# A change to a kernel

A Trainium2 kernel in raw Bass. Each change is traced through the code before it is run; then its result is given, and at the end why.

## The inputs

From the reference program:

~~~python
kernel_name = 'mk_xattn_ffn_d1_seqx_r2_4e8f8d'
~~~

The reference program's inputs, by name, type and shape:

~~~text
x: float32 [2, 2048, 512]
ctx_1024: float32 [2, 77, 512]
L0_xattn_Wq: float32 [512, 512]
L0_xattn_bq: float32 [512]
L0_xattn_Wk: float32 [512, 512]
L0_xattn_bk: float32 [512]
L0_xattn_Wv: float32 [512, 512]
L0_xattn_bv: float32 [512]
L0_xattn_Wo: float32 [512, 512]
L0_xattn_bo: float32 [512]
L0_ffn_clip_x: float32 [1]
L0_ffn_clip_down: float32 [1]
L0_ffn_w_gate: float32 [1408, 512]
L0_ffn_w_up: float32 [1408, 512]
L0_ffn_w_down: float32 [512, 1408]
~~~

## The kernel

This version passes the check below. Parts that the changes do not touch are left out, as marked.

~~~python
from contextlib import ExitStack
import concourse.bass as bass
from concourse import mybir
F32, F32R, BF16 = mybir.dt.float32, mybir.dt.float32r, mybir.dt.bfloat16
ALU, ACT, AX = mybir.AluOpType, mybir.ActivationFunctionType, mybir.AxisListType
P = 128
B, N, C = 2, 2048, 512
KEYS = 77
HEADS, HD = 16, 32
I = 1408
TILE = 512
TILES = B * N // TILE
SUBS = TILE // P
KT = C // P
GH = P // HD
GK = GH * KEYS
IT = I // P
SCALE = float(HD) ** -0.5
EPS = 1e-5
ROUND = 1.5 * 2.0 ** 23
QMAX = 127.0
REDUCE_MAX = bass.bass_isa.ReduceOp.max
SLOTS = 6
PIECES = [(0, 1), (1, 3), (3, 6), (6, 9), (9, IT)]
SECOND_HALF = [("Q", 0), ("T", 0), ("Q", 1), ("A", 0), ("T", 1), ("Q", 2), ("A", 1), ("T", 2), ("Q", 3), ("A", 2),
               ("T", 3), ("A", 3)]
TAKEN = [("Q", 0), ("T", 0), ("Q", 1), ("T", 1), ("A", 0), ("Q", 2), ("T", 2), ("A", 1), ("Q", 3), ("A", 2),
         ("T", 3), ("A", 3)]
LN2_AT = {("T", 0): "M", ("A", 0): "01", ("A", 1): "23", ("A", 2): "R"}
COUNT = dict(
    ln1_stats=SUBS, ln1_mean=SUBS, ln1_var=1, ln1_rstd=1, ln1_out=SUBS,
    xT=KT, x_lead=KT, x_trail=KT, q_proj=KT, q_lead=KT, q_trail=KT,
    scores=2 * SUBS, row_max=2 * SUBS, neg_max=2 * SUBS, exps=2 * SUBS, row_sum=SUBS, inv_sum=2 * SUBS, probs=2 * SUBS,
    pT=2 * KT, pT_copy0=KT, pT_copy1=KT, attn=2 * KT, o_lead=KT, o_trail=KT, res_bias=1,
    o_proj=SUBS, x1=SUBS, ln2_stats=SUBS, ln2_mean=SUBS, ln2_keep=1, ln2_var=1, ln2_rstd=1, neg_mean=1,
    abs_dev=SUBS, ln2_max=SUBS, rstd_keep=1, dev_scaled=1,
    max_run=1, norm2=SUBS, magic2=2, int2=1, clip2=1, xq_T=2, xq_copy=2,
    gate_up=IT, silu=IT, h=IT, h_max=IT, h_run=1,
    magic3=len(PIECES), int3=len(PIECES), clip3=len(PIECES), down=SUBS, scaled=SUBS, summed=SUBS,
)
def build(nc, x, ctxT, WqT, WkT, WvT, WoT, bq, bk, bv, bo, clip_x, clip_down, w_gate, w_up, w_down, out):
    x1_dram = nc.dram_tensor("x1_dram", (TILES, P, SUBS, C), F32, kind="Internal").ap()
    h_dram = nc.dram_tensor("h_dram", (TILES - SLOTS, P, IT, TILE), F32, kind="Internal").ap()
    swd_dram = nc.dram_tensor("swd_dram", (P, KT), F32, kind="Internal").ap()
    x_v = x.rearrange("b (n p s) c -> n b p s c", p=P, s=SUBS)
    out_v = out.rearrange("b (n p s) c -> n b p s c", p=P, s=SUBS)
    top = ExitStack()
    with top:
        sems = {}
        def sem(name):
            if name not in sems:
                sems[name] = top.enter_context(nc.semaphore(name))
            return sems[name]
        def after(eng, step, t, k=None):
            if isinstance(t, int) and t < 0:
                return
            n = COUNT[step]
            eng.wait_ge(sem(step), n * t + (n if k is None else k + 1))
        def done(ins, step):
            ins.then_inc(sem(step), 1)
        def landed(eng, name, n):
            if isinstance(n, int) and n <= 0:
                return
            eng.wait_ge(sem(name), 16 * n)
        def sb(stack, name, shape, dt):
            return stack.enter_context(nc.sbuf_tensor(name, shape, dt))
        wguT = sb(top, "wguT", [P, KT, 2 * I], BF16)
        wdT = sb(top, "wdT", [P, IT, C], BF16)
        ident = sb(top, "ident", [P, P], F32)
        ident_b = sb(top, "ident_b", [P, P], BF16)
        sgu = sb(top, "sgu", [P, 2 * IT], F32)
        sgu_x = sb(top, "sgu_x", [P, 2 * IT], F32)
        swd = sb(top, "swd", [P, KT], F32)
        mv2 = sb(top, "mv2", [P, TILES, SUBS, 2], F32)
        rstd2 = sb(top, "rstd2", [P, TILES, SUBS], F32)
        amax = sb(top, "amax", [P, 2, SUBS], F32)
        hmax = sb(top, "hmax", [P, 2, IT], F32)
        cst = sb(top, "cst", [P, 16], F32)
        half = sb(top, "half", [P, SUBS], F32)
        ps = top.enter_context(nc.psum_tensor("ps", [P, 8, 512], F32))
        s1 = ExitStack()
        top.enter_context(s1)
        xin = sb(s1, "xin", [P, 2, SUBS, C], F32)
        res = sb(s1, "res", [P, 2, SUBS, C], F32)
        xT = sb(s1, "xT", [P, 2, KT, TILE], F32R)
        qT = sb(s1, "qT", [P, 2, KT, TILE], F32R)
        oT = sb(s1, "oT", [P, 2, KT, TILE], F32R)
        wq = sb(s1, "wq", [P, 2, KT, C], F32R)
        wo = sb(s1, "wo", [P, 2, KT, C], F32R)
        kbd = sb(s1, "kbd", [P, B, 2, KT, GK], F32R)
        v_sb = sb(s1, "v_sb", [KEYS, B, C], F32)
        pr = sb(s1, "pr", [P, SUBS, HEADS * KEYS], F32)
        pT = sb(s1, "pT", [KEYS, GH, TILE], F32)
        bo_b = sb(s1, "bo_b", [P, C], F32)
        dev = sb(s1, "dev", [P, 2, C], F32)
        neg_mean = sb(s1, "neg_mean", [P, SUBS], F32)
        stats = sb(s1, "stats", [P, SUBS, 6], F32)
        stats2 = sb(s1, "stats2", [P, SUBS, 6], F32)
        mv1 = sb(s1, "mv1", [P, SUBS, 2], F32)
# ... lines 100 to 128 left out
        MAGIC, CX, CD, EX, ED, SX, INVX, SH, INVH, MX, MXA, MH, MHA, SPARE, NMAGIC, SPARE_ACT = range(16)
        def col(c):
            return cst[:, c:c + 1]
        ctx_sb = res[:, 1, :, :].rearrange("p s c -> p (s c)")[:, 0:KT * B * KEYS].rearrange("p (k n) -> p k n", k=KT)
        wk_raw, wv_raw = xin[:, 0, :, :], xin[:, 1, :, :]
        NGU, NW = 2 * IT, 2 * IT + KT
        BATCHES = [(s * IT + a, min(4, IT - a)) for s in range(2) for a in range(0, IT, 4)]
        D_STAGE = [pr[:, :, :].rearrange("p s n -> p (s n)")[:, r * I:(r + 1) * I] for r in range(KT - 1)]
        D_STAGE.append(res[:, 1, :, :].rearrange("p s c -> p (s c)")[:, KT * B * KEYS:KT * B * KEYS + I])
        block = top.enter_context(nc.Block())
        def pairs(eng, body):
            body(0, True, False)
            with eng.Fori(1, TILES // 2 - 1) as i:
                body(i, False, False)
            body(TILES // 2 - 1, False, True)
        def pick(ap, i):
            if isinstance(i, int):
                return ap[i]
            return ap[bass.ds(i, 1)].squeeze(0)
        def number(eng, t):
            return t if isinstance(t, int) else eng.snap(t)
        def x_bank(t, k):
            return ps[:, k % 2 if isinstance(t, int) and t == 0 else 0, :]
        def o_bank(t, k):
            return ps[:, k % 2 if isinstance(t, int) and t == TILES - 1 else 1, :]
        def pick_slot(t):
            return hs[:, t, :, :] if isinstance(t, int) else hs[:, bass.ds(t, 1), :, :].squeeze(1)
        GU_BANK = [1 if n == 2 * IT - 1 else n % 3 for n in range(2 * IT)]
        GU_AGO = [next(d for d in range(1, 2 * IT) if GU_BANK[n - d] == GU_BANK[n]) for n in range(2 * IT)]
        def stage(j):
            if j >= NGU:
                return D_STAGE[j - NGU]
            n = max(m for m, (a, _) in enumerate(BATCHES) if a <= j)
            return gu_stage[:, n, j - BATCHES[n][0], :]
        def w_bank(j):
            if j < NGU:
                return ps[:, 4 + j % 4, :]
            first = 2 + 3 * (j % 2)
            return ps[:, first:first + 3, :].rearrange("p b n -> p (b n)")[:, 0:I]
        def w_rounded(eng, j):
            if j < NGU:
                eng.wait_ge(sem("w_int_pool"), j + 1)
            elif j % 2:
                eng.wait_ge(sem("w_int_pool"), NGU + (j - NGU) // 2 + 1)
            else:
                eng.wait_ge(sem("w_int_act"), (j - NGU) // 2 + 1)
        def w_copied(eng, j):
            if j < 0:
                return
            if j < NGU:
                eng.wait_ge(sem("w_copy_act"), j + 1)
            elif j % 2:
                eng.wait_ge(sem("w_copy_dve"), (j - NGU) // 2 + 1)
            else:
                eng.wait_ge(sem("w_copy_act"), NGU + (j - NGU) // 2 + 1)
        W_READY = [sum(1 for a, _ in BATCHES if a <= j) + max(0, j - NGU + 1) for j in range(NW)]
        def w_layout(j):
            if j < NGU:
                return wguT[:, :, j * P:(j + 1) * P], w_bank(j).rearrange("p (k n) -> p k n", n=P)
            return wdT[:, :, (j - NGU) * P:(j - NGU + 1) * P], w_bank(j).rearrange("p (i n) -> p i n", n=P)
        @block.sync
        def _(sp):
# ... lines 191 to 194 left out
            def load_gu(n):
                a, m = BATCHES[n]
                w, row = (w_gate, a * P) if a < IT else (w_up, (a - IT) * P)
                sp.dma_start(gu_stage[:, n, 0:m, :], w[row:row + m * P, :].rearrange("(u p) c -> p u c", p=P))\
                  .then_inc(sem(f"ld_gu{n}"), 16)
# ... lines 200 to 219 left out
            def store_x1(t, par):
                row = number(sp, t)
                after(sp, "x1", t)
                sp.dma_start(pick(x1_dram, row), res[:, par, :, :]).then_inc(sem(f"st_x1{par}"), 16)
            def body(i, first, last):
                for par in range(2):
# ... lines 226 to 236 left out
                    if last and par:
                        after(sp, "xT", TILES - 1)
                        for q in range(2):
                            landed(sp, f"st_x1{q}", 1)
# ... lines 241 to 243 left out
            pairs(sp, body)
            store_x1(TILES - 1, 1)
            for par in range(2):
                landed(sp, f"st_x1{par}", TILES // 2)
            sp.wait_ge(sem("scale_x"), 2)
            sp.dma_start(sw_pk[:, :], swd_dram.rearrange("p k -> (p k)").partition_broadcast(P))\
              .then_inc(sem("ld_sw"), 16)
            with sp.Fori(0, TILES // 2 - 1) as i:
                for par in range(2):
                    ahead = number(sp, i * 2 + 2 + par)
                    after(sp, "int2", i * 2 + par)
                    sp.dma_start(x1in[:, par, :, :], pick(x1_dram, ahead)).then_inc(sem(f"ld_y{par}"), 16)
            for t in range(SLOTS, TILES):
                for it in range(IT):
                    after(sp, "h", t, it)
                    n = (t - SLOTS) * IT + it
                    sp.dma_start(h_dram[t - SLOTS, :, it, :], hst[:, n % 2, :]).then_inc(sem(f"st_h{n % 2}"), 16)
            for par in range(2):
                after(sp, "int2", TILES - 2 + par)
                sp.dma_start(x1in[:, par, :, :], x1_dram[par]).then_inc(sem(f"ld_z{par}"), 16)
            spilled = (TILES - SLOTS) * IT
            landed(sp, "st_h0", (spilled + 1) // 2)
            landed(sp, "st_h1", spilled // 2)
# ... lines 267 to 284 left out
            pairs(sp, out_body)
            landed(sp, "st_o0", TILES // 2)
            landed(sp, "st_o1", TILES // 2 - 1)
            landed(sp, "st_last", SUBS)
        @block.gpsimd
        def _(pool):
# ... lines 291 to 305 left out
            def w_round(j):
                pool.wait_ge(sem("w_inv"), W_READY[j])
                w = stage(j)
                pool.tensor_scalar(w, w, winv[:, j:j + 1], ROUND, ALU.mult, ALU.add).then_inc(sem("w_int_pool"), 1)
            def ln1(t):
                after(pool, "ln1_var", t)
                after(pool, "ln1_out", t - 1)
                done(pool.tensor_tensor(rstd1[:, :], var1[:, :], half[:, :], ALU.pow), "ln1_rstd")
            def ln2_(t):
                after(pool, "ln2_var", t)
                after(pool, "dev_scaled", t - 1)
                done(pool.tensor_tensor(rs2[:, :], var2[:, :], half[:, :], ALU.pow), "ln2_rstd")
            def tile(t, par, nth, first, last):
                landed(pool, f"ld_r{par}", nth)
                done(pool.tensor_tensor(res[:, par, :, :], res[:, par, :, :],
                                        bo_b[:, :].unsqueeze(1).to_broadcast([P, SUBS, C]), ALU.add), "res_bias")
                for k in range(SUBS):
                    for hf in range(2):
                        after(pool, "inv_sum", t, 2 * k + hf)
                        heads = slice(2 * GH * hf, 2 * GH * (hf + 1))
                        rows = pr[:, k, :].rearrange("p (h n) -> p h n", n=KEYS)[:, heads]
                        done(pool.tensor_tensor(rows, rows,
                                                inv[:, k, heads].unsqueeze(2).to_broadcast([P, 2 * GH, KEYS]),
                                                ALU.mult), "probs")
                if not last:
                    ln1(t + 2)
                if not (first and par == 0):
                    ln2_(t - 1)
            def w_trail(m):
                raw, w = ((wk_raw, wq), (wv_raw, wo))[m]
                pool.wait_ge(sem("w_lead"), m + 1)
                pool.tensor_tensor(w[:, 1, :, :], raw, w[:, 0, :, :].bitcast(F32), ALU.subtract)\
                    .then_inc(sem("w_split"), 1)
            for n, (a, m) in enumerate(BATCHES):
                for j in range(a, a + m):
                    w_round(j)
# ... lines 342 to 347 left out
            def body(i, first, last):
                for par in range(2):
                    tile(i * 2 + par, par, i + 1, first, last)
            pairs(pool, body)
            ln2_(TILES - 1)
            pool.wait_ge(sem("amax"), 1)
            pool.partition_all_reduce(col(MXA), col(MX), P, REDUCE_MAX).then_inc(sem("amax_all"), 1)
            pool.wait_ge(sem("hmax"), 1)
            pool.partition_all_reduce(col(MHA), col(MH), P, REDUCE_MAX).then_inc(sem("hmax_all"), 1)
            def out_body(i, first, last):
                for par in range(2):
                    t = i * 2 + par
                    landed(pool, f"ld_z{par}", i + 1)
                    for k in range(SUBS):
                        after(pool, "scaled", t, k)
                        row = x1in[:, par, k, :]
                        done(pool.tensor_tensor(row, row, sg[:, k % 2, :], ALU.add), "summed")
            pairs(pool, out_body)
        @block.scalar
        def _(act):
            def w_round(j):
                act.wait_ge(sem("w_inv"), W_READY[j])
                w = stage(j)
                act.activation(w, w, ACT.Identity, bias=col(MAGIC), scale=winv[:, j:j + 1])\
                   .then_inc(sem("w_int_act"), 1)
            def w_copy(j):
                act.wait_ge(sem("w_T"), j + 1)
                dst, src = w_layout(j)
                act.activation(dst, src, ACT.Identity, bias=col(NMAGIC)).then_inc(sem("w_copy_act"), 1)
            def w_lead(m):
                raw, w = ((wk_raw, wq), (wv_raw, wo))[m]
                act.wait_ge(sem("ld_wq" if m == 0 else "ld_wo"), 16)
                act.activation(w[:, 0, :, :], raw, ACT.Copy).then_inc(sem("w_lead"), 1)
            act.wait_ge(sem("kbd0"), 1)
            act.wait_ge(sem("ld_bk"), 16)
            for g in range(KT):
                act.wait_ge(sem("k_proj"), g + 1)
                for b in range(B):
                    for j in range(GH):
                        rows = slice(HD * j, HD * (j + 1))
                        act.activation(kbd[rows, b, 0, g, j * KEYS:(j + 1) * KEYS],
                                       ps[rows, g, b * KEYS:(b + 1) * KEYS], ACT.Identity,
                                       bias=bqk[rows, 1, g:g + 1]).then_inc(sem("k_lead"), 1)
            w_lead(0)
            act.wait_ge(sem("magic"), 2)
            for j in range(NGU):
                w_copy(j)
                if j == 3:
                    w_lead(1)
            act.wait_ge(sem("ld_bq"), 16)
            def x_lead(t, k):
                after(act, "xT", t, k)
                after(act, "q_proj", t - 1)
                done(act.activation(xT[:, 0, k, :], x_bank(t, k), ACT.Copy), "x_lead")
            def q_lead(t, g):
                after(act, "q_proj", t, g)
                after(act, "scores", t - 1)
                done(act.activation(qT[:, 0, g, :], ps[:, g % 2, :], ACT.Identity, bias=bqk[:, 0, g:g + 1]), "q_lead")
            def exps(t, k, hf):
                if k == 0 and hf == 0:
                    after(act, "inv_sum", t - 1)
                after(act, "neg_max", t, 2 * k + hf)
                for h in range(2 * GH * hf, 2 * GH * (hf + 1)):
                    src = ps[:, 2 + h // GH, (h % GH) * KEYS:(h % GH + 1) * KEYS]
                    sums = dict(accum_out=sm[:, k, h:h + 1]) if hf == 0 else {}
                    m = act.activation(pr[:, k, h * KEYS:(h + 1) * KEYS], src, ACT.Exp, bias=nmx[:, k, h:h + 1],
                                       scale=SCALE, **sums)
                done(m, "exps")
            def pT_copy0(t, g):
                after(act, "pT", t, 2 * g)
                if g:
                    after(act, "attn", t, 2 * (g - 1))
                else:
                    after(act, "attn", t - 1)
                done(act.activation(pT[:, 0:2, :], ps[0:KEYS, 2:4, :], ACT.Copy), "pT_copy0")
            def abs_dev(t, par, k):
                after(act, "neg_mean", t)
                if k >= 2:
                    after(act, "ln2_max", t, k - 2)
                else:
                    after(act, "ln2_max", t - 1, k + 2)
                done(act.activation(dev[:, k % 2, :], res[:, par, k, :], ACT.Abs, bias=neg_mean[:, k:k + 1]),
                     "abs_dev")
            def o_lead(t, g):
                after(act, "attn", t, 2 * g + 1)
                if g == 0:
                    after(act, "o_proj", t - 1)
                done(act.activation(oT[:, 0, g, :], ps[:, 6 + g % 2, :], ACT.Copy), "o_lead")
            def tile(t, par, first, last):
                for k in range(SUBS):
                    if not last and k == SUBS - 1:
                        x_lead(t + 1, k)
                    exps(t, k, 0)
                    if not last and k < SUBS - 1:
                        x_lead(t + 1, k)
                    exps(t, k, 1)
                for s in TAKEN:
                    if s[0] == "Q" and not last:
                        q_lead(t + 1, s[1])
                    if s[0] == "T":
                        pT_copy0(t, s[1])
                    if s[0] == "A":
                        o_lead(t, s[1])
                    ln2_step = LN2_AT.get(s, "") if not first else ""
                    for k in range(SUBS):
                        if str(k) in ln2_step:
                            abs_dev(t - 1, 1 - par, k)
            w_round(NGU)
            for k in range(KT):
                x_lead(0, k)
            w_round(NGU + 2)
            for g in range(KT):
                q_lead(0, g)
                if g == 1:
                    w_copy(NGU)
            w_copy(NGU + 2)
            act.wait_ge(sem("ld_cx"), 16)
            act.activation(col(EX), col(CX), ACT.Exp, scale=-1.0).then_inc(sem("e_clip"), 1)
            act.wait_ge(sem("ld_cd"), 16)
            act.activation(col(ED), col(CD), ACT.Exp, scale=-1.0).then_inc(sem("e_clip"), 1)
            def body(i, first, last):
                tile(i * 2, 0, first, False)
                tile(i * 2 + 1, 1, False, last)
            pairs(act, body)
            act.activation(col(SPARE_ACT), col(MAGIC), ACT.Silu)
            act.wait_ge(sem("scale_x"), 2)
            def first_magic2():
                for k in range(SUBS):
                    after(act, "norm2", 0, k)
                    row = x1in[:, 0, k, :]
                    done(act.activation(row, row, ACT.Identity, bias=col(MAGIC), scale=col(INVX)),
                         "magic2" if k >= 2 else "first_magic2")
            def magic2(t, par, hf):
                after(act, "norm2", t, 2 * hf + 1)
                rows = x1in[:, par, 2 * hf:2 * hf + 2, :]
                done(act.activation(rows, rows, ACT.Identity, bias=col(MAGIC), scale=col(INVX)), "magic2")
            def xq_copy(t, par, b):
                after(act, "xq_T", t, b)
                after(act, "gate_up", t - 2)
                src = ps[:, 6 + b, :].bitcast(BF16).rearrange("p (k n) -> p k n", k=2)
                done(act.activation(xqT[:, par, 2 * b:2 * b + 2, :], src, ACT.Copy), "xq_copy")
            first_magic2()
            xq_copy(0, 0, 0)
            xq_copy(0, 0, 1)
            def gate_body(i, first, last):
                for par in range(2):
                    t = i * 2 + par
                    for it in range(IT):
                        n = par * IT + it
                        after(act, "gate_up", t, it)
                        if it >= 2:
                            after(act, "h", t, it - 2)
                        else:
                            after(act, "h", t - 1, IT + it - 2)
                        done(act.activation(sg[:, n % 2, :], ps[:, 2 * GU_BANK[n], :], ACT.Silu,
                                            scale=sgu_x[:, it:it + 1]), "silu")
                        if not (last and par) and it in (2, 3):
                            magic2(t + 1, 1 - par, it - 2)
                        if not (last and par) and it in (8, 9):
                            xq_copy(t + 1, 1 - par, it - 8)
            pairs(act, gate_body)
            act.wait_ge(sem("scale_h"), 1)
            def out_body(i, first, last):
                for par in range(2):
                    t = i * 2 + par
                    for m, (a, b) in enumerate(PIECES):
                        if last and m == 0:
                            landed(act, f"ld_h{par}", 1)
                        blk = (hs[:, par, a:b, :] if last else pick_slot(t)[:, a:b, :])
                        done(act.activation(blk, blk, ACT.Identity, bias=col(MAGIC), scale=col(INVH)), "magic3")
            pairs(act, out_body)
        @block.vector
        def _(dve):
            links = [0]
            def link(ins):
                links[0] += 1
                ins.then_inc(sem("dve_link"), 1)
                dve.wait_ge(sem("dve_link"), links[0])
            def carry():
                dve.memset(col(SPARE), 0.0)
# ... lines 528 to 531 left out
            def w_max(a, m, rows):
                link(dve.tensor_reduce(wamax[:, a:a + m], rows, AX.X, ALU.max, apply_absolute_value=True))
                link(dve.reciprocal(winv[:, a:a + m], wamax[:, a:a + m]))
                dve.tensor_scalar(winv[:, a:a + m], winv[:, a:a + m], QMAX, None, ALU.mult).then_inc(sem("w_inv"), 1)
            def w_max_gu(n):
                dve.wait_ge(sem(f"ld_gu{n}"), 16)
                w_max(*BATCHES[n], gu_stage[:, n, 0:BATCHES[n][1], :])
            def w_max_d(r):
                dve.wait_ge(sem(f"ld_d{r}"), 16)
                w_max(NGU + r, 1, D_STAGE[r])
            def w_copy(j):
                dve.wait_ge(sem("w_T"), j + 1)
                dst, src = w_layout(j)
                dve.tensor_scalar(dst, src, ROUND, None, ALU.subtract).then_inc(sem("w_copy_dve"), 1)
# ... lines 546 to 566 left out
            def ln1_stats(t, par, nth, k):
                if k == 0:
                    landed(dve, f"ld_x{par}", nth)
                    after(dve, "ln1_mean", t - 1)
                done(dve.bn_stats(stats[:, k, :], xin[:, par, k, :]), "ln1_stats")
            def ln1_mean(t):
                after(dve, "ln1_out", t - 1)
                after(dve, "ln1_stats", t)
                carry()
                for k in range(SUBS):
                    done(dve.bn_aggr(mv1[:, k, :], stats[:, k, :]), "ln1_mean")
                after(dve, "ln1_mean", t)
                after(dve, "ln1_rstd", t - 1)
                done(dve.tensor_scalar(var1[:, :], mv1[:, :, 1], EPS, None, ALU.add), "ln1_var")
            def ln1(t, par, nth):
                for k in range(SUBS):
                    ln1_stats(t, par, nth, k)
                ln1_mean(t)
            def ln1_out(t, par):
                after(dve, "ln1_rstd", t)
                for k in range(SUBS):
                    row = xin[:, par, k, :]
                    done(dve.tensor_scalar(row, row, mv1[:, k, 0:1], rstd1[:, k:k + 1], ALU.subtract, ALU.mult),
                         "ln1_out")
            def x_trail(t, k):
                after(dve, "x_lead", t, k)
                done(dve.tensor_tensor(xT[:, 1, k, :], x_bank(t, k), xT[:, 0, k, :].bitcast(F32), ALU.subtract),
                     "x_trail")
            def q_trail(t, g):
                after(dve, "q_lead", t, g)
                done(dve.scalar_tensor_tensor(qT[:, 1, g, :], ps[:, g % 2, :], bqk[:, 0, g:g + 1],
                                              qT[:, 0, g, :].bitcast(F32), ALU.add, ALU.subtract), "q_trail")
            def row_max(t, k, hf):
                after(dve, "scores", t, 2 * k + hf)
                heads = slice(2 * GH * hf, 2 * GH * (hf + 1))
                src = ps[:, 2 + 2 * hf:4 + 2 * hf, 0:GK].rearrange("p g (h n) -> p g h n", n=KEYS)
                if k == 0 and hf == 0:
                    after(dve, "neg_max", t - 1)
                done(dve.tensor_reduce(mx[:, k, heads], src, AX.X, ALU.max), "row_max")
                after(dve, "row_max", t, 2 * k + hf)
                if k == 0 and hf == 0:
                    after(dve, "exps", t - 1)
                done(dve.tensor_scalar(nmx[:, k, heads], mx[:, k, heads], -SCALE, None, ALU.mult), "neg_max")
            def inv_sum(t, k, hf):
                after(dve, "exps", t, 2 * k + hf)
                heads = slice(2 * GH * hf, 2 * GH * (hf + 1))
                if hf:
                    done(dve.tensor_reduce(sm[:, k, heads], pr[:, k, :].rearrange("p (h n) -> p h n", n=KEYS)[:, heads],
                                           AX.X, ALU.add), "row_sum")
                    after(dve, "row_sum", t, k)
                if k == 0 and hf == 0:
                    after(dve, "probs", t - 1)
                done(dve.reciprocal(inv[:, k, heads], sm[:, k, heads]), "inv_sum")
            def pT_copy1(t, g):
                after(dve, "pT", t, 2 * g + 1)
                if g:
                    after(dve, "attn", t, 2 * (g - 1) + 1)
                else:
                    after(dve, "attn", t - 1)
                done(dve.tensor_scalar(pT[:, 2:4, :], ps[0:KEYS, 4:6, :], 1.0, None, ALU.mult), "pT_copy1")
            def o_trail(t, g):
                after(dve, "o_lead", t, g)
                done(dve.tensor_tensor(oT[:, 1, g, :], ps[:, 6 + g % 2, :], oT[:, 0, g, :].bitcast(F32),
                                       ALU.subtract), "o_trail")
            def x1(t, par, k):
                after(dve, "o_proj", t, k)
                after(dve, "res_bias", t)
                done(dve.tensor_tensor(res[:, par, k, :], o_bank(t, k), res[:, par, k, :], ALU.add), "x1")
            def ln2_stats(t, par):
                after(dve, "x1", t)
                for k in range(SUBS):
                    done(dve.bn_stats(stats2[:, k, :], res[:, par, k, :]), "ln2_stats")
                after(dve, "ln2_var", t - 1)
                after(dve, "ln2_stats", t)
                carry()
                for k in range(SUBS):
                    done(dve.bn_aggr(mvt[:, k, :], stats2[:, k, :]), "ln2_mean")
                after(dve, "ln2_mean", t)
                after(dve, "abs_dev", t - 1)
                done(dve.tensor_scalar(neg_mean[:, :], mvt[:, :, 0], -1.0, None, ALU.mult), "neg_mean")
                done(dve.tensor_scalar(pick_tile(mv2, t), mvt[:, :, :], 1.0, None, ALU.mult), "ln2_keep")
                after(dve, "ln2_rstd", t - 1)
                done(dve.tensor_scalar(var2[:, :], mvt[:, :, 1], EPS, None, ALU.add), "ln2_var")
            def pick_tile(buf, t):
                return buf[:, t] if isinstance(t, int) else buf[:, bass.ds(t, 1)].squeeze(1)
            def ln2_max(t, k):
                after(dve, "abs_dev", t, k)
                if k == 0:
                    after(dve, "max_run", t - 1)
                done(dve.tensor_reduce(amax[:, 0, k:k + 1], dev[:, k % 2, :], AX.X, ALU.max), "ln2_max")
            def ln2_run(t):
                after(dve, "ln2_rstd", t)
                done(dve.tensor_scalar(pick_tile(rstd2, t), rs2[:, :], 1.0, None, ALU.mult), "rstd_keep")
                after(dve, "ln2_max", t)
                done(dve.tensor_tensor(amax[:, 0, :], amax[:, 0, :], rs2[:, :], ALU.mult), "dev_scaled")
                after(dve, "dev_scaled", t)
                done(dve.tensor_tensor(amax[:, 1, :], amax[:, 1, :], amax[:, 0, :], ALU.max), "max_run")
            def norm2(t, par, nth, subs=range(SUBS)):
                landed(dve, f"ld_y{par}", nth)
                for k in subs:
                    row = x1in[:, par, k, :]
                    done(dve.tensor_scalar(row, row, pick_tile(mv2, t)[:, k, 0:1], pick_tile(rstd2, t)[:, k:k + 1],
                                           ALU.subtract, ALU.mult), "norm2")
            def tile(t, par, nth2, first, last):
                for k in range(SUBS):
                    row_max(t, k, 0)
                    if k:
                        inv_sum(t, k - 1, 1)
                    if nth2 is not None:
                        ln1_stats(t + 2, par, nth2, k)
                    if not last and k == SUBS - 1:
                        x_trail(t + 1, k)
                    if not (first and par == 0):
                        x1(t - 1, 1 - par, k)
                    row_max(t, k, 1)
                    if not last and k < SUBS - 1:
                        x_trail(t + 1, k)
                    inv_sum(t, k, 0)
                inv_sum(t, SUBS - 1, 1)
                if nth2 is not None:
                    ln1_mean(t + 2)
                for s in TAKEN:
                    if s[0] == "Q" and not last:
                        q_trail(t + 1, s[1])
                    if s[0] == "T":
                        pT_copy1(t, s[1])
                    if s[0] == "A":
                        o_trail(t, s[1])
                    ln2_step = LN2_AT.get(s, "") if not (first and par == 0) else ""
                    if "M" in ln2_step:
                        ln2_stats(t - 1, 1 - par)
                    for k in range(SUBS):
                        if str(k) in ln2_step:
                            ln2_max(t - 1, k)
                    if "R" in ln2_step:
                        ln2_run(t - 1)
                    if last and s == ("T", 3):
                        norm2(0, 0, 1)
                    if s == ("T", 3) and nth2 is not None:
                        ln1_out(t + 2, par)
            ln1(0, 0, 1)
            ln1_out(0, 0)
            for k in range(KT):
                x_trail(0, k)
            w_max_d(2)
            w_max_d(3)
            dve.tensor_scalar(sgu[:, :], wamax[:, 0:NGU], 1.0 / QMAX, None, ALU.mult).then_inc(sem("w_scale"), 1)
            dve.tensor_scalar(swd[:, :], wamax[:, NGU:NW], 1.0 / QMAX, None, ALU.mult).then_inc(sem("w_scale"), 1)
            for g in range(KT):
                q_trail(0, g)
                if g == 0:
                    ln1(1, 1, 1)
                if g == 2:
                    w_copy(NGU + 1)
            ln1_out(1, 1)
            w_copy(NGU + 3)
            def body(i, first, last):
                for par in range(2):
                    tile(i * 2 + par, par, None if last else i + 2, first, last and par == 1)
            pairs(dve, body)
            dve.wait_ge(sem("e_clip"), 2)
            for e in (EX, ED):
                link(dve.tensor_scalar(col(e), col(e), 1.0, None, ALU.add))
                link(dve.reciprocal(col(e), col(e)))
            t = TILES - 1
            after(dve, "max_run", t - 1)
            after(dve, "dev_scaled", t - 1)
            for k in range(SUBS):
                x1(t, 1, k)
                after(dve, "x1", t, k)
                done(dve.bn_stats(stats2[:, k, :], res[:, 1, k, :]), "ln2_stats")
                after(dve, "ln2_stats", t, k)
                done(dve.bn_aggr(mvt[:, k, :], stats2[:, k, :]), "ln2_mean")
                after(dve, "ln2_mean", t, k)
                if k == SUBS - 1:
                    done(dve.tensor_scalar(var2[:, :], mvt[:, :, 1], EPS, None, ALU.add), "ln2_var")
                if k >= 2:
                    after(dve, "ln2_max", t, k - 2)
                dve.tensor_scalar(dev[:, k % 2, :], res[:, 1, k, :], mvt[:, k, 0:1], None, ALU.subtract)\
                   .then_inc(sem("last_dev"), 1)
                dve.wait_ge(sem("last_dev"), k + 1)
                done(dve.tensor_reduce(amax[:, 0, k:k + 1], dev[:, k % 2, :], AX.X, ALU.max,
                                       apply_absolute_value=True), "ln2_max")
            ln2_run(t)
            after(dve, "max_run", t)
            dve.tensor_reduce(col(MX), amax[:, 1, :], AX.X, ALU.max).then_inc(sem("amax"), 1)
            done(dve.tensor_scalar(mv2[:, t], mvt[:, :, :], 1.0, None, ALU.mult), "ln2_keep")
            dve.wait_ge(sem("amax_all"), 1)
            link(dve.tensor_scalar(col(SX), col(MXA), col(EX), 1.0 / QMAX, ALU.mult, ALU.mult))
            dve.reciprocal(col(INVX), col(SX)).then_inc(sem("scale_x"), 1)
            dve.tensor_scalar(sgu_x[:, :], sgu[:, :], col(SX), None, ALU.mult).then_inc(sem("scale_x"), 1)
            def first_round2(par):
                for k in range(SUBS):
                    last_k = k == SUBS - 1
                    dve.wait_ge(sem("magic2" if k >= 2 else "first_magic2"), k % 2 + 1)
                    ins = dve.tensor_scalar(xq[:, k, :], x1in[:, par, k, :], ROUND, QMAX, ALU.subtract, ALU.min)
                    if last_k:
                        done(ins, "int2")
                        after(dve, "int2", 0)
                    else:
                        link(ins)
                    done(dve.tensor_scalar(xq[:, k, :], xq[:, k, :], -QMAX - 1.0, None, ALU.max),
                         "clip2" if last_k else "first_clip2")
            def int2(t, par):
                after(dve, "magic2", t)
                after(dve, "xq_T", t - 1)
                done(dve.tensor_scalar(xq[:, :, :], x1in[:, par, :, :], ROUND, QMAX, ALU.subtract, ALU.min), "int2")
            def clip2(t):
                after(dve, "int2", t)
                done(dve.tensor_scalar(xq[:, :, :], xq[:, :, :], -QMAX - 1.0, None, ALU.max), "clip2")
            dve.wait_ge(sem("scale_x"), 2)
            first_round2(0)
            for par in range(2):
                landed(dve, f"st_x1{par}", TILES // 2)
            def gate_body(i, first, last):
                for par in range(2):
# ... lines 783 to 817 left out
            pairs(dve, gate_body)
            after(dve, "h_run", TILES - 1)
            dve.tensor_reduce(col(MH), hmax[:, 1, :], AX.X, ALU.max).then_inc(sem("hmax"), 1)
            dve.wait_ge(sem("hmax_all"), 1)
# ... lines 822 to 826 left out
            def round3(t, par, m, last):
                a, b = PIECES[m]
                after(dve, "magic3", t, m)
                if m == 0:
                    after(dve, "down", t - 2)
                src = hs[:, par, a:b, :] if last else pick_slot(t)[:, a:b, :]
                blk = hq[:, par, a:b, :]
                done(dve.tensor_scalar(blk, src, ROUND, QMAX, ALU.subtract, ALU.min), "int3")
                after(dve, "int3", t, m)
                done(dve.tensor_scalar(blk, blk, -QMAX - 1.0, None, ALU.max), "clip3")
            def scaled(t, par, k):
                after(dve, "down", t, k)
                if k >= 2:
                    after(dve, "summed", t, k - 2)
                else:
                    after(dve, "summed", t - 1, k + 2)
                done(dve.tensor_tensor(sg[:, k % 2, :], ps[:, 4 * par + k, :], sw_b[:, :], ALU.mult), "scaled")
            def out_body(i, first, last):
                for par in range(2):
                    t = i * 2 + par
                    for m in range(len(PIECES)):
                        round3(t, par, m, last)
                        if m and not (first and par == 0) and not (last and par):
                            scaled(t - 1, 1 - par, m - 1)
                    if last and par:
                        for k in range(SUBS):
                            scaled(t - 1, 1 - par, k)
            pairs(dve, out_body)
            for k in range(SUBS):
                scaled(TILES - 1, 1, k)
        @block.tensor
        def _(pe):
# ... lines 859 to 874 left out
            def w_T(j):
                w_rounded(pe, j)
                if j < NGU:
                    w_copied(pe, j - 4)
                elif j < NGU + 2:
                    pe.wait_ge(sem("k_trail"), KT * B * GH)
                    w_copied(pe, NGU - 1)
                else:
                    w_copied(pe, j - 2)
                w, dst = stage(j), w_bank(j)
                for k in range(w.shape[1] // P):
                    m = pe.transpose(dst[:, k * P:(k + 1) * P], w[:, k * P:(k + 1) * P], ident[:, :])
                m.then_inc(sem("w_T"), 1)
            for j in range(NGU):
                w_T(j)
            def products(dst, n, stationary, moving):
                for s, (a, b) in enumerate(((0, 0), (1, 0), (0, 1))):
                    for k in range(n):
                        m = pe.matmul(dst, stationary(a, k), moving(b, k), start=(s == 0 and k == 0),
                                      stop=(s == 2 and k == n - 1))
                return m
            def x_T(t, par, k):
                after(pe, "ln1_out", t)
                alone = isinstance(t, int) and t == 0
                if k > alone:
                    after(pe, "x_trail", t, k - 1 - alone)
                elif not alone:
                    after(pe, "q_trail", t - 1, 2)
                for s in range(SUBS):
                    m = pe.transpose(x_bank(t, k)[:, s * P:(s + 1) * P], xin[:, par, s, k * P:(k + 1) * P], ident[:, :])
                done(m, "xT")
            def q_proj(t, g):
                if g == 0:
                    after(pe, "x_trail", t)
                elif g == 1:
                    after(pe, "x1", t - 2)
                else:
                    after(pe, "q_trail", t, g - 2)
                done(products(ps[:, g % 2, :], KT,
                              lambda a, k: wq[:, a, k, g * P:(g + 1) * P], lambda b, k: xT[:, b, k, :]), "q_proj")
            def scores(t, par, k, hf):
                for g in (2 * hf, 2 * hf + 1):
                    if g == 2 * hf:
                        if k:
                            after(pe, "exps", t, 2 * (k - 1) + hf)
                        else:
                            after(pe, "q_trail", t)
                            after(pe, f"pT_copy{hf}", t - 1)
                    m = products(ps[:, 2 + g, 0:GK], 1,
                                 lambda a, _: qT[:, a, g, k * P:(k + 1) * P], lambda b, _: kbd[:, par, b, g, :])
                done(m, "scores")
            def p_T(t, g):
                after(pe, "probs", t, 2 * (SUBS - 1) + g // 2)
                for hf in range(2):
                    if g:
                        after(pe, f"pT_copy{hf}", t, g - 1)
                    else:
                        after(pe, "exps", t, 2 * (SUBS - 1) + hf)
                    for j in (2 * hf, 2 * hf + 1):
                        h = g * GH + j
                        for k in range(SUBS):
                            m = pe.transpose(ps[0:KEYS, 2 + j, k * P:(k + 1) * P], pr[:, k, h * KEYS:(h + 1) * KEYS],
                                             ident[:, :])
                    done(m, "pT")
            def attn(t, par, g):
                after(pe, "pT_copy0", t, g)
                after(pe, "pT_copy1", t, g)
                if g >= 2:
                    after(pe, "o_trail", t, g - 2)
                else:
                    after(pe, "o_trail", t - 1, g + 2)
                for j in range(GH):
                    h = g * GH + j
                    m = pe.matmul(ps[HD * j:HD * (j + 1), 6 + g % 2, :], v_sb[:, par, h * HD:(h + 1) * HD],
                                  pT[:, j, :], start=True, stop=True)
                    if j % 2:
                        done(m, "attn")
            def o_proj(t, k):
                alone = isinstance(t, int) and t == TILES - 1
                if k > alone:
                    after(pe, "x1", t, k - 1 - alone)
                elif k == 0:
                    after(pe, "o_trail", t)
                    if alone:
                        after(pe, "x1", t - 1)
                    else:
                        after(pe, "q_trail", t + 1)
                done(products(o_bank(t, k), KT,
                              lambda a, g: oT[:, a, g, k * P:(k + 1) * P], lambda b, g: wo[:, b, g, :]), "o_proj")
            def tile(t, par, first, last):
                for k in range(SUBS):
                    scores(t, par, k, 0)
                    if not last and k == SUBS - 1:
                        x_T(t + 1, 1 - par, k)
                    if not (first and par == 0):
                        o_proj(t - 1, k)
                    if not last and k < SUBS - 1:
                        x_T(t + 1, 1 - par, k)
                    scores(t, par, k, 1)
                for s in SECOND_HALF:
                    if s[0] == "Q" and not last:
                        q_proj(t + 1, s[1])
                    if s[0] == "T":
                        p_T(t, s[1])
                    if s[0] == "A":
                        attn(t, par, s[1])
            pe.wait_ge(sem("k_trail"), KT * B * GH)
            for k in range(KT):
                x_T(0, 0, k)
            pe.wait_ge(sem("w_split"), 2)
            for g in range(KT):
                q_proj(0, g)
                if g:
                    w_T(NGU + g - 1)
            w_T(NW - 1)
            w_copied(pe, NW - 1)
            w_copied(pe, NW - 2)
            def body(i, first, last):
                for par in range(2):
                    tile(i * 2 + par, par, first, last and par == 1)
            pairs(pe, body)
            for k in range(SUBS):
                o_proj(TILES - 1, k)
            def xq_T(t):
                def one(k, s):
                    dst = ps[:, 6 + k // 2, :].bitcast(BF16)[:, (k % 2) * TILE + s * P:(k % 2) * TILE + (s + 1) * P]
                    return pe.transpose(dst, xq[:, s, k * P:(k + 1) * P], ident_b[:, :])
                if isinstance(t, int) and t == 0:
                    after(pe, "o_trail", TILES - 1)
                    for s in range(SUBS):
                        last_s = s == SUBS - 1
                        pe.wait_ge(sem("clip2" if last_s else "first_clip2"), 1 if last_s else s + 1)
                        for k in range(KT):
                            m = one(k, s)
                            if last_s and k % 2:
                                done(m, "xq_T")
                    return
                after(pe, "clip2", t)
                after(pe, "xq_copy", t - 1)
                for k in range(KT):
                    for s in range(SUBS):
                        m = one(k, s)
                    if k % 2:
                        done(m, "xq_T")
            xq_T(0)
            after(pe, "x1", TILES - 1)
            def gate_body(i, first, last):
                for par in range(2):
                    t = i * 2 + par
                    after(pe, "xq_copy", t)
                    for it in range(IT):
                        n = par * IT + it
                        ago = it - GU_AGO[n]
                        if ago >= 0:
                            after(pe, "h", t, ago)
                        else:
                            after(pe, "h", t - 1, IT + ago)
                        for part in range(2):
                            for k in range(KT):
                                m = pe.matmul(ps[:, 2 * GU_BANK[n] + part, :],
                                              wguT[:, k, part * I + it * P:part * I + (it + 1) * P],
                                              xqT[:, par, k, :], start=(k == 0), stop=(k == KT - 1))
                        done(m, "gate_up")
                        if not (last and par) and it == 7:
                            xq_T(t + 1)
            pairs(pe, gate_body)
            after(pe, "h", TILES - 1)
            def out_body(i, first, last):
                for par in range(2):
                    t = i * 2 + par
                    if last and par:
                        after(pe, "clip3", t)
                        after(pe, "scaled", t - 2)
                        for k in range(SUBS):
                            for j in range(IT):
                                mm = pe.matmul(ps[:, 4 * par + k, :], hq[:, par, j, k * P:(k + 1) * P],
                                               wdT[:, j, :], start=(j == 0), stop=(j == IT - 1))
                            done(mm, "down")
                        continue
                    for m, (a, b) in enumerate(PIECES):
                        after(pe, "clip3", t, m)
                        for k in range(SUBS):
                            if m == 0:
                                after(pe, "scaled", t - 2, k)
                            for j in range(a, b):
                                mm = pe.matmul(ps[:, 4 * par + k, :], hq[:, par, j, k * P:(k + 1) * P],
                                               wdT[:, j, :], start=(j == 0), stop=(j == IT - 1))
                            if m == len(PIECES) - 1:
                                done(mm, "down")
            pairs(pe, out_body)
_SHAPE = (B, N, C)
def kernel(**inputs):
# ... lines 1067 to 1069 left out
    def a(name):
        return np.asarray(inputs[name])
# ... lines 1072 to 1083 left out
    args = [nc.dram_tensor(k, v.shape, mybir.dt.from_np(v.dtype), kind="ExternalInput").ap()
            for k, v in arrays.items()]
    out = nc.dram_tensor("out", _SHAPE, F32, kind="ExternalOutput").ap()
# ... lines 1087 to 1089 left out
~~~

## The check

Each version is built for the chip and then run in the instruction-level simulator with its race detector on. The run must end, and the outputs must be finite and agree with the reference within bounds. A version can fail by a data race, a semaphore race, a deadlock, NaN or inf, wrong values, a read of memory that it has not written, or a refusal by the build. The simulator fills memory that was never written with NaN and refuses most reads of bytes that still belong to an earlier tile.

## Change 1, to the kernel above

~~~diff
--- before.py
+++ after.py
@@ -27,6 +27,8 @@
 TAKEN = [("Q", 0), ("T", 0), ("Q", 1), ("T", 1), ("A", 0), ("Q", 2), ("T", 2), ("A", 1), ("Q", 3), ("A", 2),
          ("T", 3), ("A", 3)]
 LN2_AT = {("T", 0): "M", ("A", 0): "01", ("A", 1): "23", ("A", 2): "R"}
+LAST_FILL = {("Q", 0): 2, ("Q", 1): 3}
+LN2_AT_LAST = {("A", 0): "M", ("A", 1): "01", ("A", 2): "23", ("A", 3): "R"}
 COUNT = dict(
     ln1_stats=SUBS, ln1_mean=SUBS, ln1_var=1, ln1_rstd=1, ln1_out=SUBS,
     xT=KT, x_lead=KT, x_trail=KT, q_proj=KT, q_lead=KT, q_trail=KT,
@@ -441,14 +443,14 @@
                     if not last and k < SUBS - 1:
                         x_lead(t + 1, k)
                     exps(t, k, 1)
-                for s in TAKEN:
+                for s in (SECOND_HALF if last else TAKEN):
                     if s[0] == "Q" and not last:
                         q_lead(t + 1, s[1])
                     if s[0] == "T":
                         pT_copy0(t, s[1])
                     if s[0] == "A":
                         o_lead(t, s[1])
-                    ln2_step = LN2_AT.get(s, "") if not first else ""
+                    ln2_step = (LN2_AT_LAST if last else LN2_AT).get(s, "") if not first else ""
                     for k in range(SUBS):
                         if str(k) in ln2_step:
                             abs_dev(t - 1, 1 - par, k)
@@ -676,7 +678,7 @@
                         ln1_stats(t + 2, par, nth2, k)
                     if not last and k == SUBS - 1:
                         x_trail(t + 1, k)
-                    if not (first and par == 0):
+                    if not (first and par == 0) and not (last and k in LAST_FILL.values()):
                         x1(t - 1, 1 - par, k)
                     row_max(t, k, 1)
                     if not last and k < SUBS - 1:
@@ -685,14 +687,16 @@
                 inv_sum(t, SUBS - 1, 1)
                 if nth2 is not None:
                     ln1_mean(t + 2)
-                for s in TAKEN:
+                for s in (SECOND_HALF if last else TAKEN):
                     if s[0] == "Q" and not last:
                         q_trail(t + 1, s[1])
                     if s[0] == "T":
                         pT_copy1(t, s[1])
                     if s[0] == "A":
                         o_trail(t, s[1])
-                    ln2_step = LN2_AT.get(s, "") if not (first and par == 0) else ""
+                    if last and s in LAST_FILL:
+                        x1(t - 1, 1 - par, LAST_FILL[s])
+                    ln2_step = (LN2_AT_LAST if last else LN2_AT).get(s, "") if not (first and par == 0) else ""
                     if "M" in ln2_step:
                         ln2_stats(t - 1, 1 - par)
                     for k in range(SUBS):
@@ -950,28 +954,40 @@
                     if j % 2:
                         done(m, "attn")
             def o_proj(t, k):
-                alone = isinstance(t, int) and t == TILES - 1
-                if k > alone:
-                    after(pe, "x1", t, k - 1 - alone)
-                elif k == 0:
+                if isinstance(t, int) and t == TILES - 1:
+                    after(pe, "x1", t, k - 2)
+                elif k:
+                    after(pe, "x1", t, k - 1)
+                else:
                     after(pe, "o_trail", t)
-                    if alone:
-                        after(pe, "x1", t - 1)
-                    else:
-                        after(pe, "q_trail", t + 1)
+                    after(pe, "q_trail", t + 1)
                 done(products(o_bank(t, k), KT,
                               lambda a, g: oT[:, a, g, k * P:(k + 1) * P], lambda b, g: wo[:, b, g, :]), "o_proj")
+            def o_part(g):
+                after(pe, "o_trail", TILES - 1, g)
+                if g == 0:
+                    after(pe, "x1", TILES - 2)
+                for k in range(2):
+                    for s, (a, b) in enumerate(((0, 0), (1, 0), (0, 1))):
+                        m = pe.matmul(o_bank(TILES - 1, k), oT[:, a, g, k * P:(k + 1) * P], wo[:, b, g, :],
+                                      start=(g == 0 and s == 0), stop=(g == KT - 1 and s == 2))
+                    if g == KT - 1:
+                        done(m, "o_proj")
             def tile(t, par, first, last):
                 for k in range(SUBS):
                     scores(t, par, k, 0)
                     if not last and k == SUBS - 1:
                         x_T(t + 1, 1 - par, k)
-                    if not (first and par == 0):
+                    if not (first and par == 0) and not (last and k in LAST_FILL.values()):
                         o_proj(t - 1, k)
                     if not last and k < SUBS - 1:
                         x_T(t + 1, 1 - par, k)
                     scores(t, par, k, 1)
                 for s in SECOND_HALF:
+                    if last and s[0] == "A" and s[1]:
+                        o_part(s[1] - 1)
+                    if last and s in LAST_FILL:
+                        o_proj(t - 1, LAST_FILL[s])
                     if s[0] == "Q" and not last:
                         q_proj(t + 1, s[1])
                     if s[0] == "T":
@@ -993,7 +1009,8 @@
                 for par in range(2):
                     tile(i * 2 + par, par, first, last and par == 1)
             pairs(pe, body)
-            for k in range(SUBS):
+            o_part(KT - 1)
+            for k in range(2, SUBS):
                 o_proj(TILES - 1, k)
             def xq_T(t):
                 def one(k, s):
~~~

### Trace

**Step 1. The hunks in order.**
- Constants: `LAST_FILL` = Q0→2, Q1→3. `LN2_AT_LAST` puts M at A0, "01" at A1, "23" at A2 and R at A3.
- ACT `tile`: in the last tile it walks `SECOND_HALF` with the new LN2 table. Touches pT, oT and dev.
- DVE `tile`, first half: in the last tile, x1(t-1,2) and x1(t-1,3) are skipped.
- DVE `tile`, second half: new order, with those two x1 placed at Q0 and Q1. Touches bank 1 and res[:,0].
- PE `o_proj`: the waits are rewritten. New `o_part(g)` accumulates k=0 and k=1 of tile 7 in banks 0 and 1.
- PE `tile`: o_proj(6,2) and o_proj(6,3) move to Q0 and Q1. o_part(0..2) precede attn 1..3.
- PE tail: o_part(3), then o_proj(7,2) and o_proj(7,3).

**Step 2. Which calls see `last`.** TILES = 4096/512 = 8. `pairs` calls the final body with the integer 3, so t = 6 and 7 are integers. PE and DVE pass `last and par == 1`; ACT passes `last` only with par 1. All three therefore switch in tile 7 only, with t-1 = 6. In the Fori trips `isinstance(t, int)` is false, so o_proj takes `elif k` or `else`, the same waits as the old code. o_proj(6,0) still waits o_trail(6) and q_trail(7).

**Step 3. Orders in tile 7, second half.**
- PE: o_proj(6,2), p_T0, o_proj(6,3), attn0, p_T1, o_part0, attn1, p_T2, o_part1, attn2, p_T3, o_part2, attn3, o_part3.
- ACT: copy0(0), o_lead0, copy0(1), o_lead1, abs_dev 0 and 1, copy0(2), o_lead2, abs_dev 2 and 3, copy0(3), o_lead3.
- DVE: x1(6,2), copy1(0), x1(6,3), o_trail0, ln2_stats(6), copy1(1), o_trail1, ln2_max 0 and 1, copy1(2), o_trail2, ln2_max 2 and 3, copy1(3), norm2, o_trail3, ln2_run(6).

**Step 4. Can Q0 and Q1 lock?** o_proj(6,2) waits x1 ≥ 24+2, which DVE reaches at k=1 of the first half. x1(6,2) waits o_proj ≥ 27. o_proj(6,3) waits x1 ≥ 27, and p_T0 in front of it waits only probs and exps. copy1(0) needs p_T0; x1(6,3) needs o_proj ≥ 28, which PE gives before attn0. No cycle here.

**Step 5. Can oT be overwritten while o_proj(6,2) or o_proj(6,3) reads it?** oT's second dimension is lead and trail, so the tiles share it. `if g == 0: after(act, "o_proj", t - 1)` makes o_lead(7,0) wait for 4*6+4 = 28, and later leads follow it on ACT. o_trail(7,g) waits o_lead(7,g). The moved readers are finished by then. PE issues o_proj(6,3) before attn0, so ACT's wait is also reachable.

**Step 6. Can o_part lock?** o_part(0) waits o_trail ≥ 29 and x1 ≥ 28. DVE issues x1(6,3) and o_trail0 on the strength of attn0 alone, which precedes o_part(0). o_part(1) waits o_trail1, from o_lead1, from attn1, which precedes it. The same holds for 2 and 3. attn1 needs copy1(1); DVE puts ln2_stats(6) before that, waiting x1(6), ln2_var(5), abs_dev(5) and ln2_rstd(5). Pool issues ln2_(5) at the end of tile 6, so ln2_rstd(5) is met; x1(6) and ln2_var(5) are DVE's own earlier work, and ACT issues abs_dev(5) in tile 6.

**Step 7. LN2 pieces across ACT and DVE.** abs_dev(6,0) and (6,1) need neg_mean(6) (DVE at A0) and ln2_max(5,2) and (5,3), both from tile 6. ln2_max(6,0) follows o_trail1 on DVE, and ACT issues abs_dev just after o_lead1. abs_dev(6,2) waits ln2_max(6,0), issued at A1. ln2_run waits ln2_rstd(6): Pool's ln2_(6) follows tile 7's probs and waits ln2_var(6), from DVE's A0. These all progress, and the tail's waits on max_run(6) and dev_scaled(6) still follow ln2_run(6).

**Step 8. Is bank 0 free for o_part(0)?** Its last readers are q_lead and q_trail(7,2). PE waited `after(pe, "q_trail", t)` in scores(7,0,0), and q_trail waits q_lead. Bank 1 was last read by x1(6,3); `after(pe, "x1", TILES - 2)` closes it. Until o_proj reaches 29, nothing on ACT or DVE reads bank 0 or 1: copies use 2 to 5, and o_lead and o_trail use 6 and 7. The Trainium skill on PSUM asks for semaphore protection by bank, and that holds.

**Step 9. Does interleaving break accumulation?** Two groups stay open through transposes into banks 2–5 and attn into 6–7. The Trainium skill's PSUM page says first_mm clears only the bank holding the output, so each group keeps its bits. `start=(g == 0 and s == 0)` is the first write per k. Each k gets 4 groups × 3 products, the same set as `products`; only the summation order changes. Operands keep their shapes and dtypes.

**Step 10. o_proj counts for tile 7.** o_part increments only at g = 3: k=0 to 29, k=1 to 30. PE matmuls complete in program order, so the increment covers the whole group. o_proj(7,2) waits x1 ≥ 29 before reusing bank 0; o_proj(7,3) waits x1 ≥ 30 for bank 1. DVE's tail x1(7,0) and x1(7,1) wait 29 and 30. The dropped `o_trail(7)` wait in `alone` is replaced by o_part(0..3), the last needing 32, before o_proj(7,2).

**Step 11. Did the removed first-half waits protect anything else?** x1(6,1) and x1(6,2) stood before scores(7,2,1) and (7,3,1). Those score banks are guarded by `after(pe, "exps", t, 2 * (k - 1) + hf)`, and exps waits neg_max, which waits row_max. Nothing in banks 2–5 needed x1.

**Step 12. norm2 and SP.** norm2(0,0,1) stays at T3 and waits ld_y0. Part of SP's body is left out. The printed load condition is xT(7) and one store per half, and store_x1 waits x1(t). All x1(6) increments come at Q1, before T3 on DVE, so a store of tile 6 ahead of the load is served. res[:,0] is read by ln2_stats only after `after(dve, "x1", t)`.

**Step 13. Weighing.** No fault was found. The riskiest new access is o_part(0) writing banks 0 and 1 in mid-tile. It is closed by `after(pe, "x1", TILES - 2)` for bank 1, by the earlier q_trail(7) wait for bank 0, and by `after(pe, "o_trail", TILES - 1, g)` for oT. The remaining doubt is the unprinted SP body. The forecast is a pass.

Verdict before the run: it passes the check (chance of passing: 90 in 100).

### Result

The version passed the check.

## Why change 1 passed

A near version deadlocked:

~~~text
DeadlockException: Deadlock detected!
simulate(): machine quiescent with 31 timeline(s) still parked — deadlock:
  core 0 I-1644: parked on SemWait { wait: SyncWait { sync_type: semaphore, id: 190, ant_name: Some("o_proj"), wait_mode: sem_ge_imm, wait_value: Some(28), wait_reg: None }, receive_overhead_ns: 8 }
  core 0 I-177: parked on SemWait { wait: SyncWait { sync_type: semaphore, id: 127, ant_name: Some("x1"), wait_mode: sem_ge_imm, wait_value: Some(28), wait_reg: None }, receive_overhead_ns: 0 }
[cut]
~~~

From that version to this one (the hunks that bear on the fault; 5 others are left out):

~~~diff
--- before.py
+++ after.py
@@ -28,6 +28,6 @@
          ("T", 3), ("A", 3)]
 LN2_AT = {("T", 0): "M", ("A", 0): "01", ("A", 1): "23", ("A", 2): "R"}
-LAST_FILL = {("Q", 1): 1, ("Q", 2): 2, ("Q", 3): 3}
-LN2_AT_LAST = {("A", 3): "M0123R"}
+LAST_FILL = {("Q", 0): 2, ("Q", 1): 3}
+LN2_AT_LAST = {("A", 0): "M", ("A", 1): "01", ("A", 2): "23", ("A", 3): "R"}
 COUNT = dict(
     ln1_stats=SUBS, ln1_mean=SUBS, ln1_var=1, ln1_rstd=1, ln1_out=SUBS,
~~~

The riskiest place is the pair of tile 6 output projections pushed into tile 7's second half. `o_lead(7,0)` overwrites `oT`, so `after(act, "o_proj", t - 1)` makes it wait for o_proj ≥ 4*6+4 = 28. So o_proj(6,3), and x1(6,2) which feeds it, must not be queued behind anything that waits for `o_lead(7,0)`; it is enough that they stand before ("A", 0) on PE and on DVE. `LAST_FILL = {("Q", 0): 2, ("Q", 1): 3}` does that: both Q slots precede ("A", 0) in `SECOND_HALF`, on PE and on DVE.

The near version had `{("Q", 1): 1, ("Q", 2): 2, ("Q", 3): 3}`. ("Q", 2) stands after ("A", 0) in both `TAKEN` and `SECOND_HALF`. There x1(6,2) sits on DVE behind o_trail(7,0), which needs o_lead(7,0), which needs o_proj ≥ 28. o_proj(6,3), the 28th increment, waits x1 ≥ 27, which is x1(6,2): a cycle. I-1644, parked on o_proj ≥ 28, is likely o_lead(7,0). I-177, parked on x1 ≥ 28, is likely SP's `store_x1`, a victim; the message names neither instruction.

The deciding rule comes from the code: a queue must not hold, behind a wait, the work that feeds that wait. By the printed waits, switching ACT and DVE to `SECOND_HALF` alone would not have broken this cycle (not run).

On a chip. No chip run of this version is shown, and a pass in the simulator leaves that open.

The trace in hindsight. The forecast was right. Steps 4 and 5 decided it: o_proj(6,2) and o_proj(6,3) stand before attn0 on PE, and ACT's wait for 28 is reachable. Step 6 is false in "on the strength of attn0 alone": x1(6,3) needs o_proj ≥ 28 from o_proj(6,3), and o_trail0 comes through o_lead0, which needs that 28 as well as attn0. Both precede o_part(0), so its conclusion stands. Step 8 is false as worded in "Until o_proj reaches 29, nothing on ACT or DVE reads bank 0 or 1": x1(6,3) reads bank 1 at o_proj 28; it holds only once x1 is 28, which o_part(0) awaits. The other counts (26, 27, 28, 29, 30, 32) recompute. Step 12 is inexact in "All x1(6) increments come at Q1": x1(6,0) and x1(6,1) stand in the first half, x1(6,2) at Q0, and only x1(6,3) at Q1; all are in by Q1, which is what its argument needs. Step 12 rested partly on SP's left-out lines; the pass settles that doubt for the simulator only.

To carry over. When work of the previous tile is moved into later slots of in-order queues, check that every increment needed by a buffer-reuse wait is issued, with its own feeders on each engine, ahead of the first instruction queued behind that wait.
